# A change to a kernel

A Trainium2 kernel in raw Bass. Each change is traced through the code before it is run; then its result is given, and at the end why.

## The inputs

From the reference program:

~~~python
kernel_name = 'mk_hybrid_d1_jaxref_r8_94b945'
~~~

The reference program's inputs, by name, type and shape:

~~~text
L0_attn_a_x: float32 [4, 1024, 128]
L0_attn_a_Wq: float32 [128, 16, 64]
L0_attn_a_Wk: float32 [128, 16, 64]
L0_attn_a_Wv: float32 [128, 16, 64]
L0_attn_a_Wo: float32 [16, 64, 128]
L0_attn_a_proj: float32 [64, 64]
L0_attn_a_W1: float32 [128, 512]
L0_attn_a_b1: float32 [512]
L0_attn_a_W2: float32 [512, 128]
L0_attn_a_b2: float32 [128]
L0_attn_a_ln1_g: float32 [128]
L0_attn_a_ln1_b: float32 [128]
L0_attn_a_ln2_g: float32 [128]
L0_attn_a_ln2_b: float32 [128]
L0_attn_b_Wq: float32 [128, 128]
L0_attn_b_Wk: float32 [128, 128]
L0_attn_b_Wv: float32 [128, 128]
L0_attn_b_Wo: float32 [128, 128]
L0_attn_b_bo: float32 [128]
L0_ffn_router_w: float32 [160, 128]
L0_ffn_expert_bias: float32 [160]
L0_ffn_w_gate: float32 [160, 64, 128]
L0_ffn_w_down: float32 [160, 128, 64]
L0_ffn_w_gate_shared: float32 [64, 128]
L0_ffn_w_down_shared: float32 [128, 64]
~~~

## The kernel

This version passes the check below. Parts that the changes do not touch are left out, as marked.

~~~python
import itertools
from contextlib import ExitStack
import concourse.bass as bass
import numpy as np
from concourse import mybir
F32 = mybir.dt.float32
BF16 = mybir.dt.bfloat16
I32 = mybir.dt.int32
ALU = mybir.AluOpType
ACT = mybir.ActivationFunctionType
AX = mybir.AxisListType
P = 128
BATCH, SEQ, DM = 4, 1024, 128
TOKENS = BATCH * SEQ
TILES = TOKENS // P
TPB = SEQ // P
HALF = 512
HA, DH, MF = 16, 64, 64
PAIRS = HA // 2
HD = HA * DH
DFF = 512
FFC = DFF // P
# ... lines 23 to 33 left out
EXPERTS, TOPK, INTER = 160, 8, 64
ROUTED_SCALE = 2.5
HALVES = 2
# ... lines 37 to 47 left out
HALF_SLOTS = HALF_GROUPS * GROUP_SLOTS
# ... lines 49 to 66 left out
ZERO_FILLS = 13
# ... lines 68 to 72 left out
class Memory:
# ... lines 74 to 82 left out
    def sbuf(self, name, shape, dtype=F32, side=None):
        return self.ctx.enter_context(self.nc.sbuf_tensor(f"{self.stage}_{name}", shape, dtype, side=side))
    def psum(self, name, shape, dtype=F32):
        return self.ctx.enter_context(self.nc.psum_tensor(f"{self.stage}_{name}", shape, dtype))
    def sem(self, name):
        self.sems.append(self.nc.alloc_semaphore(name=f"{self.stage}_{name}"))
        return self.sems[-1]
    def block(self):
        return self.ctx.enter_context(self.nc.Block())
def bc(ap, n):
    return ap.unsqueeze(2).to_broadcast([ap.shape[0], ap.shape[1], n])
def rsqrt(nc, out, var, eps, guess, half):
# ... lines 95 to 99 left out
    for _ in range(3):
        dve.drain()
        dve.tensor_tensor(guess, out, out, ALU.mult)
        dve.drain()
        dve.tensor_tensor(guess, guess, half, ALU.mult)
# ... lines 105 to 117 stand in the diff
    F.w1, F.w2 = m.sbuf("w1", [P, DFF]), m.sbuf("w2", [P, FFC, DM])
    F.b1, F.b2 = m.sbuf("b1", [P, FFC]), m.sbuf("b2", [P, DM])
    F.g1, F.g2, F.o2b = (m.sbuf(n, [P, DM]) for n in ("g1", "g2", "o2b"))
    return F
# ... lines 122 to 127 stand in the diff
        proj2 = m1.sbuf("proj2", [P, P])
# ... lines 129 to 135 stand in the diff
        offset_row, sums = m1.sbuf("offset_row", [P, DM]), m1.sbuf("sums", [P, DM])
        shares = m1.sbuf("shares", [P, FFC])
        ffn_landed, ffn_summed, sums_ready, rows_added = (m1.sem(n) for n in ("ffn_landed", "ffn_summed", "sums_ready", "rows_added"))
        psT = m1.psum("psT", [P, 2, HALF])
        psF = m1.psum("psF", [P, RING_F, 2, HALF])
        x_landed = [m1.sem(f"x_landed{b}") for b in range(BATCH)]
        cleared, ident_made, zeros_made, zeroed, landed = (m1.sem(n) for n in ("cleared", "ident_made", "zeros_made", "zeroed", "landed"))
        key_landed, query_landed = m1.sem("key_landed"), m1.sem("query_landed")
        proj_landed, fold_done, folded = m1.sem("proj_landed"), m1.sem("fold_done"), m1.sem("folded")
        xn_ready, x_turned, xnT_ready, feats, taken = (m1.sem(n) for n in ("xn_ready", "x_turned", "xnT_ready", "feats", "taken"))
        row_ready, turned, one_ready, spread = m1.sem("row_ready"), m1.sem("turned"), m1.sem("one"), m1.sem("spread")
        neg_ready = m1.sem("neg_ready")
        block = m1.block()
        both = "p a n -> p (a n)"
        @block.sync
        def _(sp):
            for b in range(BATCH):
                sp.dma_start(G.x[:, b, :, :], x[b].rearrange("(t p) d -> p t d", p=P)).then_inc(x_landed[b], 16)
                if b == 0:
                    sp.dma_start(wkT[:], W["wkT"].rearrange("(c p) d -> p c d", p=P)).then_inc(key_landed, 16)
                    sp.wait_ge(zeroed, 1)
                    for h in range(2):
                        sp.dma_start(proj2[h * DH:(h + 1) * DH, h * MF:(h + 1) * MF], W["projT"]).then_inc(proj_landed, 16)
            sp.dma_start(wqT[:], W["wqT"].rearrange("(c p) d -> p c d", p=P)).then_inc(query_landed, 16)
            for dst, src in ((wq, W["wq"]), (wk, W["wk"]), (wv, W["wv"])):
                sp.dma_start(dst[:], src.rearrange("d h k -> d (h k)")).then_inc(landed, 16)
            sp.dma_start(wo[:], W["wo"].rearrange("h k o -> k h o")).then_inc(landed, 16)
            sp.dma_start(F.w1[:], W["w1"]).then_inc(ffn_landed, 16)
            sp.dma_start(F.w2[:], W["w2"].rearrange("(c p) o -> p c o", p=P)).then_inc(ffn_landed, 16)
            sp.dma_start(F.b1[:], W["b1"]).then_inc(ffn_landed, 16)
            for dst, src in ((gain1, W["ln1_g"]), (offset1, W["ln1_b"])):
                sp.dma_start(dst[:], src.unsqueeze(1)).then_inc(ffn_landed, 16)
# ... lines 168 to 177 stand in the diff
            pool.memset(proj2[:], 0.0).then_inc(zeroed, 1)
            pool.memset(G.ident[:], 0.0).then_inc(cleared, 1)
            pool.memset(G.ones[:], 1.0)
            pool.wait_ge(cleared, 1)
            pool.affine_select(out=G.ident[:], in_=G.ident[:], compare_op=ALU.not_equal, fill=1.0, base=0,
                               pattern=[[-1, P]], channel_multiplier=1).then_inc(ident_made, 1)
            pool.memset(G.zeros[:], 0.0).then_inc(zeros_made, 1)
# ... lines 185 to 192 left out
        def _(pe):
            def fold(ps, w):
                for c in range(PAIRS):
                    last = nc.tensor.matmul(ps[:, c // 4, (c % 4) * P:(c % 4 + 1) * P], w[:, c, :], proj2[:], start=True, stop=True)
                last.then_inc(fold_done, 1)
            def turn(b, u):
                pe.wait_ge(xn_ready, 2 * b + u + 1)
                if b:
                    pe.wait_ge(xnT_ready, 2 * b + u - 1)
                for t in range(4):
# ... lines 203 to 220 stand in the diff
            pe.wait_ge(ident_made, 1)
            for u in range(2):
                turn(0, u)
            for b in range(BATCH):
                features(b)
            pe.wait_ge(query_landed, 16)
# ... lines 227 to 233 stand in the diff
                last = nc.tensor.matmul(psF[:, 0, 1, 0:DM], G.ones[:], F.w2[:, c, :], start=(c == 0), stop=(c == FFC - 1))
            last.then_inc(ffn_summed, 1)
            pe.wait_ge(row_ready, 1)
            nc.tensor.transpose(psF[0:1, 1, 0, 0:P], rowmax[:], G.ident[:]).then_inc(turned, 1)
            pe.wait_ge(one_ready, 1)
            nc.tensor.matmul(psF[:, 2, 0, 0:1], G.ones[0:1, :], allmax[:], start=True, stop=True).then_inc(spread, 1)
        @block.scalar
        def _(act):
            def take_fold(w, ps):
# ... lines 243 to 252 stand in the diff
            nc.scalar.activation(shares[:], psF[:, 0, 0, 0:FFC], ACT.Copy).then_inc(sums_ready, 1)
            nc.scalar.activation(sums[:], psF[:, 0, 1, 0:DM], ACT.Copy).then_inc(sums_ready, 1)
        @block.vector
        def _(dve):
            def norm(b):
# ... lines 258 to 271 left out
                for turn in range(3):
# ... lines 273 to 278 left out
                    if turn != 1:
                        yield
                nc.vector.drain()
                for t in range(TPB):
                    last = nc.vector.tensor_scalar(G.xn[:, b, t, :], G.x[:, b, t, :], moments[:, b % 2, t, 0:1], rstd[:, t:t + 1],
                                                   ALU.subtract, ALU.mult)
                    if t % 4 == 3:
# ... lines 286 to 296 stand in the diff
            for _ in range(PIECES_FIRST):
                next(pieces)
            for b in range(BATCH):
                peaks(b)
            assert next(pieces, "done") == "done"
            nc.vector.drain()
            nc.vector.reduce_max(rowmax[:], pmax[:].rearrange("p a b -> p (a b)"), AX.X).then_inc(row_ready, 1)
            dve.wait_ge(turned, 1)
            nc.vector.reduce_max(allmax[:], psF[0:1, 1, 0, 0:P], AX.X).then_inc(one_ready, 1)
            dve.wait_ge(spread, 1)
            nc.vector.tensor_scalar(ngmax[:], psF[:, 2, 0, 0:1], -1.0, None, ALU.mult).then_inc(neg_ready, 1)
# ... lines 308 to 310 left out
def routing(nc, m, hs, hsig, xnT, stats, moments, var, half_var, rstd, picked=None, before=None, by_scalar=None):
    R = Shared()
    R.by_scalar = by_scalar
    R.hs, R.hsig, R.xnT, R.stats, R.moments, R.var, R.half_var, R.rstd = hs, hsig, xnT, stats, moments, var, half_var, rstd
    R.wr, R.bias = m.sbuf("wr", [P, EXPERTS]), m.sbuf("bias", [P, EXPERTS])
    R.wgs, R.wds = m.sbuf("wgs", [P, INTER]), m.sbuf("wds", [INTER, DM])
    R.logits = m.sbuf("logits", [P, TPB, EXPERTS])
    R.probs = m.sbuf("probs", [P, TPB, EXPERTS])
    R.beyond = m.sbuf("beyond", [P, TPB, EXPERTS]) if by_scalar else None
    R.top, R.index = (m.sbuf(n, [P, TPB, TOPK]) for n in ("top", "index"))
    R.keys = R.top
    R.key_i, R.expert_i, R.slot_i, R.low = (m.sbuf(n, [P, TPB, TOPK], I32) for n in ("key_i", "expert_i", "slot_i", "low"))
    R.at = R.key_i[:].bitcast(mybir.dt.uint32)
    R.total, R.inverse = m.sbuf("total", [P, TPB]), m.sbuf("inverse", [P, TPB])
    R.picked = m.sbuf("picked", [P, TPB, EXPERTS], BF16) if picked is None else picked
    R.before = m.sbuf("before", [P, TPB + 1, EXPERTS], BF16) if before is None else before
    R.earlier, R.ones_bf = m.sbuf("earlier", [P, P], BF16), m.sbuf("ones_bf", [P, P], BF16)
    R.column, R.extra, R.delta, R.more = (m.sbuf(n, [P, EXPERTS]) for n in ("column", "extra", "delta", "more"))
    R.number, R.number_f = m.sbuf("number", [P, OWNERS], I32), m.sbuf("number_f", [P, OWNERS])
    R.ends = m.sbuf("ends", [P, 2, EXPERTS])
    R.share = m.sbuf("share", [1, EXPERTS], BF16)
    R.owner, R.older = m.sbuf("owner", [P, OWNERS]), m.sbuf("older", [P, OWNERS])
    R.m_done, R.m_taken, R.rn_ready, R.rT_ready, R.sig_ready, R.sig_done, R.hs_ready, R.picked_ready, R.share_ready, R.owner_ready, R.placed = (
        m.sem(n) for n in ("m_done", "m_taken", "rn_ready", "rT_ready", "sig_ready", "sig_done", "hs_ready", "picked_ready", "share_ready",
                           "owner_ready", "placed"))
    R.router_landed = m.sem("router_landed")
    return R
def routing_loads(sp, W, R):
    for dst, src in ((R.wr, W["routerT"]), (R.bias, W["expert_bias"].unsqueeze(0).to_broadcast([P, EXPERTS])),
                     (R.wgs, W["w_gate_sharedT"]), (R.wds, W["w_down_sharedT"])):
        sp.dma_start(dst[:], src).then_inc(R.router_landed, 16)
def norm_pieces(nc, dve, R, x, to, ready, free=None):
# ... lines 343 to 370 left out
        last = nc.vector.tensor_scalar(to[:, t, :], x[:, t, :], moments[:, t, 0:1], rstd[:, t:t + 1], ALU.subtract, ALU.mult)
# ... lines 372 to 383 left out
def route_on_vector(nc, dve, G, S, R, p, n, take, sigmoid_here, placed_here):
    probs, logits, top, index, keys, at, total, inverse = R.probs, R.logits, R.top, R.index, R.keys, R.at, R.total, R.inverse
    key_i, expert_i, slot_i, low, picked, before, hs, hsig = R.key_i, R.expert_i, R.slot_i, R.low, R.picked, R.before, R.hs, R.hsig
# ... lines 387 to 477 left out
    count = ends[:, 1, :].bitcast(I32)
# ... lines 479 to 490 left out
    step, turn = 1, 0
    while step < EXPERTS:
# ... lines 493 to 495 left out
        step, turn = 2 * step, 1 - turn
# ... lines 497 to 626 left out
def route_on_tensor(nc, pe, G, R, p, n, use):
    m_done, xnT, wr, wgs, wds, hs, picked, before, owner = R.m_done, R.xnT, R.wr, R.wgs, R.wds, R.hs, R.picked, R.before, R.owner
    ones_bf, earlier, share = R.ones_bf, R.earlier, R.share
# ... lines 630 to 671 left out
def attn_a(nc, stage, G, A, F, N, b, W, S, scatters):
    wq, wk, wv, wqp, wkp, wo, ngmax, zero_fills = A.wq, A.wk, A.wv, A.wqp, A.wkp, A.wo, A.ngmax, A.zero_fills
# ... lines 674 to 679 left out
    TURNED, SCORED, HIDDEN, ADDED, COUNTED = range(0, 2), range(2, 5), range(5, 7), range(7, 9), 9
    RANKS = range(10, 13)
    OWNERS_AT = (2, 1)
    with Memory(nc, stage) as m:
# ... lines 684 to 686 left out
        shift = m.sbuf("shift", [P, HA])
        arg = m.sbuf("arg", [P, 2, HD])
# ... lines 689 to 700 left out
        if b:
# ... lines 702 to 712 left out
            made = m.sem("made")
        psA = m.psum("psA", [P, 2, HALF])
        psB = m.psum("psB", [P, 4, HALF])
        psC = m.psum("psC", [P, 2, HALF])
        if b:
            B = Shared()
            by_chunk = "p (c n) -> p c n"
            B.yT = ksum[:].rearrange("p (u n) -> p u n", n=HALF)
            B.low = [qe[:, 2 * u:2 * u + 2, :].rearrange("p a n -> p (a n)").rearrange(by_chunk, n=HALF) for u in range(UNITS)]
            B.high = [a[:].rearrange("p a n -> p (a n)").rearrange(by_chunk, n=HALF) for a in (prod, qsT)]
            B.own, B.y2 = (qs[:, i, :].rearrange("p (t d) -> p t d", d=DM) for i in range(2))
# ... lines 724 to 731 stand in the diff
        sums_spread, ksum_ready, vkwo_done, vkwo_ready, prod_ready, prod_taken, qs_ready, qT_done, qsT_ready, ao_done, ao_taken = (
            m.sem(n) for n in ("sums_spread", "ksum_ready", "vkwo_done", "vkwo_ready", "prod_ready", "prod_taken", "qs_ready",
                                "qT_done", "qsT_ready", "ao_done", "ao_taken"))
        block = m.block()
        heads = "p (h k) -> p h k"
        both = "p a n -> p (a n)"
        @block.vector
        def _(dve):
            xnb = G.xn[:, b, :, :]
            dash = psB[:, 0:2, :].rearrange("p a (h k) -> p (a h) k", k=MF)
            def key_square_sums(t):
                dve.wait_ge(k_halved, t + 1)
# ... lines 744 to 753 stand in the diff
            def query_argument(t):
                dve.wait_ge(q_folded, t + 1)
                nc.vector.drain()
                nc.vector.reduce_sum(shift[:], fold4[:, t % 2, :, :], AX.X).then_inc(q_diag, 1)
# ... lines 758 to 760 left out
                else:
                    dve.wait_ge(k_exp, TPB - 1 + t)
                nc.vector.tensor_tensor(arg[:, t % 2, :].rearrange(heads, k=MF), dash, bc(shift[:], MF), ALU.subtract).then_inc(q_arg, 1)
            def normalise(t):
                dve.wait_ge(prod_ready, t + 1)
                nc.vector.reduce_sum(den[:], prod[:, t % 2, :].rearrange(heads, k=MF), AX.X).then_inc(prod_taken, 1)
# ... lines 767 to 790 left out
            taken = [ADDED[0]]
# ... lines 792 to 811 left out
            dve.wait_ge(kv_tile, TPB)
            nc.vector.tensor_copy(vk[:], psC[0:DH + 1, :, :].rearrange("p a n -> p (a n)")).then_inc(kv_out, 1)
# ... lines 814 to 823 left out
            assert next(pieces, "done") == "done"
            nc.vector.drain()
            first_norm(nc, G, N, b, 0)
            add_out(TPB - 2)
# ... lines 828 to 837 stand in the diff
            nc.gpsimd.memset(eps[:], EPS_KERNEL).then_inc(cleared, 1)
            nc.gpsimd.memset(v[:, :, :, DH:], 1.0).then_inc(cleared, 1)
            def fold_squares(t):
                pool.wait_ge(q_squared, t + 1)
                if t >= 2:
                    pool.wait_ge(q_folded, t - 1)
                else:
                    pool.wait_ge(k_diag, TPB - 1 + t)
                squares = sq[:, t % 2, :].rearrange(heads, k=DH)
                nc.gpsimd.tensor_tensor(fold2[:, t % 2, :, :], squares[:, :, 0:DH // 2], squares[:, :, DH // 2:], ALU.add).then_inc(halved, 1)
# ... lines 848 to 850 left out
                nc.gpsimd.tensor_tensor(fold4[:, t % 2, :, 0:DH // 4], fold2[:, t % 2, :, 0:DH // 4], fold2[:, t % 2, :, DH // 4:], ALU.add).then_inc(q_folded, 1)
# ... lines 852 to 892 left out
        def _(pe):
            xT = G.xnT[:, b, :]
            def key(t):
                if t >= 1:
                    pe.wait_ge(k_squared, t)
# ... lines 898 to 914 stand in the diff
                pe.wait_ge(v_ready, 2 * t + 2)
                for h in heads:
                    last = nc.tensor.matmul(psC[0:DH + 1, h // 8, (h % 8) * MF:(h % 8 + 1) * MF], v[:, t % 2, h, :],
                                            kf[:, t % 2, h * MF:(h + 1) * MF], start=(t == 0 and h % 8 == 0),
                                            stop=(t == TPB - 1), skip_group_check=True)
                if heads[-1] == HA - 1:
                    last.then_inc(kv_tile, 1)
            def query(t):
                if t:
                    pe.wait_ge(q_squared, t)
                else:
                    pe.wait_ge(k_squared, TPB)
                for u in range(2):
                    last = nc.tensor.matmul(psA[:, u, :], xT[:, t * P:(t + 1) * P], wq[:, u * HALF:(u + 1) * HALF], start=True, stop=True)
                last.then_inc(q_done, 1)
            def query_dash(t):
# ... lines 931 to 937 stand in the diff
                last.then_inc(qd_done, 1)
            def spread_sums():
                pe.wait_ge(kv_out, 1)
                for u in range(2):
                    last = nc.tensor.matmul(psC[:, u, :], G.ones[DH:DH + 1, :], vk[DH:DH + 1, u * HALF:(u + 1) * HALF], start=True, stop=True)
                last.then_inc(sums_spread, 1)
            def fold_output():
                pe.wait_ge(v_ready, 2 * TPB)
# ... lines 946 to 952 left out
            def turn(t):
                pe.wait_ge(qs_ready, t + 1)
                for u in range(2):
                    if t:
                        pe.wait_ge(qsT_ready, 2 * t + u - 1)
                    else:
                        pe.wait_ge(vkwo_ready, 1)
                    if b and p % BPH and (t, u) == OWNERS_AT:
                        next(pieces)
                        pe.wait_ge(R.m_taken, len(FILLS) + 1)
                    for c in range(4):
                        last = nc.tensor.transpose(psB[:, 2 + u, c * P:(c + 1) * P], qs[:, t % 2, (4 * u + c) * P:(4 * u + c + 1) * P], G.ident[:])
                    last.then_inc(qT_done, 1)
# ... lines 966 to 985 left out
            def fill(t, place):
                if b and (t, place) in FILLS:
                    next(pieces)
            for t in range(TPB):
                fill(t, 0)
                if t:
                    values(t, 0)
                fill(t, 1)
                key(t)
                fill(t, 2)
# ... lines 996 to 1002 stand in the diff
                        pe.wait_ge(B.sums_taken, 2)
                    add_kv(t - 1, range(HA // 2))
                    fill(t, 5)
                    add_kv(t - 1, range(HA // 2, HA))
                else:
                    values(0, 0)
                    fill(t, 5)
                    values(0, 1)
                fill(t, 6)
# ... lines 1012 to 1032 left out
        def _(act):
            def square_keys(t):
                act.wait_ge(k_done, t + 1)
                if t >= 2:
                    act.wait_ge(k_halved, t - 1)
                nc.scalar.activation(sq[:, t % 2, :], psA[:].rearrange(both), ACT.Square, scale=ROOT).then_inc(k_squared, 1)
            def key_exponentials(t):
                act.wait_ge(k_arg, t + 1)
                if t:
                    act.wait_ge(kf_ready, t)
                nc.scalar.activation(kfe[:], arg[:, t % 2, :], ACT.Exp, bias=ngmax[:]).then_inc(k_exp, 1)
            def key_features(t):
                act.wait_ge(k_exp, t + 1)
                if t >= 2:
                    act.wait_ge(kv_tile, t - 1)
                nc.scalar.activation(kf[:, t % 2, :], kfe[:], ACT.Identity, bias=eps[:]).then_inc(kf_ready, 1)
            def take_values(t, u):
# ... lines 1050 to 1056 stand in the diff
                    act.wait_ge(halved, t - 1)
                else:
                    act.wait_ge(k_halved, TPB - 1 + t)
                nc.scalar.activation(sq[:, t % 2, :], psA[:].rearrange(both), ACT.Square, scale=ROOT).then_inc(q_squared, 1)
            def query_features(t):
# ... lines 1062 to 1064 left out
                nc.scalar.activation(qe[:, t % KEPT_Q, :], arg[:, t % 2, :], ACT.Exp).then_inc(q_exp, 1)
                act.wait_ge(q_exp, t + 1)
                nc.scalar.activation(qe[:, t % KEPT_Q, :], qe[:, t % KEPT_Q, :], ACT.Identity, bias=eps[:]).then_inc(q_ready, 1)
            def take_turned(t):
                for u in range(2):
                    if b and p % BPH and (t, u) == OWNERS_AT:
                        act.wait_ge(R.m_done, len(FILLS) + 1)
                        nc.scalar.activation(G.tile_expert[0:1, p // BPH, :], psB[0:1, 3, 0:DYN_TILES], ACT.Copy).then_inc(R.m_taken, 1)
                    act.wait_ge(qT_done, 2 * t + u + 1)
                    if t >= 2:
                        act.wait_ge(ao_done, t - 1)
                    nc.scalar.activation(qsT[:, t % 2, u * HALF:(u + 1) * HALF], psB[:, 2 + u, :], ACT.Copy).then_inc(qsT_ready, 1)
# ... lines 1077 to 1146 left out
def first_norm(nc, G, N, b, u, ready=None):
# ... lines 1148 to 1156 left out
    for t in tiles:
        last = nc.vector.tensor_scalar(N.y[:, t, :], rows[:, t, :], N.mv[:, t, 0:1], N.rstd[:, t:t + 1], ALU.subtract, ALU.mult)
    if ready is not None:
        last.then_inc(ready, 1)
# ... lines 1161 to 1168 stand in the diff
        if u:
            pe.wait_ge(B.y_ready, u)
        for t in range(PER):
            last = nc.tensor.transpose(B.psT[:, u, t * P:(t + 1) * P], N.y[:, PER * u + t, :], G.ident[:])
        last.then_inc(B.turned, 1)
    def up(u, c):
        if u:
# ... lines 1176 to 1187 stand in the diff
    pe.wait_ge(B.yT_ready, 1)
    for c in range(FFC):
        up(0, c)
    turn(1)
    pe.wait_ge(B.yT_ready, 2)
    for c in range(FFC):
        up(1, c)
        down(0, c)
    for c in range(FFC):
        down(1, c)
def ffn_on_scalar(nc, act, F, B):
    def take_turned(u):
        act.wait_ge(B.turned, u + 1)
        nc.scalar.activation(B.yT[:, u, :], B.psT[:, u, :], ACT.Copy).then_inc(B.yT_ready, 1)
    def squash(u, c):
        act.wait_ge(B.up_done, FFC * u + c + 1)
        nc.scalar.activation(B.low[u][:, c, :], B.psH[:, c, :], ACT.Exp, bias=F.b1[:, c:c + 1]).then_inc(B.exp_done, 1)
        nc.scalar.activation(B.high[u][:, c, :], B.psH[:, c, :], ACT.Relu, bias=F.b1[:, c:c + 1]).then_inc(B.up_taken, 1)
# ... lines 1206 to 1212 left out
def ffn_on_gpsimd(nc, pool, G, F, N, b, B, send):
    x, own = G.x[:, b, :, :], B.own
    nc.gpsimd.tensor_tensor(x, x, F.o2b[:].unsqueeze(1).to_broadcast([P, TPB, DM]), ALU.add).then_inc(B.x_ready, 1)
    for u in range(UNITS):
# ... lines 1217 to 1219 left out
        if u:
            pool.wait_ge(B.y_ready, u)
        nc.gpsimd.tensor_tensor(own[:, here, :], N.y[:, here, :], F.g1[:].unsqueeze(1).to_broadcast([P, PER, DM]), ALU.mult).then_inc(B.scaled, 1)
        pool.wait_ge(B.scaled, u + 1)
        nc.gpsimd.tensor_tensor(own[:, here, :], own[:, here, :], F.b2[:].unsqueeze(1).to_broadcast([P, PER, DM]), ALU.add).then_inc(B.own_ready, 1)
def ffn_limits(nc, dve, G, N, b, B):
    first_norm(nc, G, N, b, 1, B.y_ready)
# ... lines 1227 to 1233 stand in the diff
    dve.wait_ge(B.own_ready, u + 1)
    dve.wait_ge(B.down_done, u + 1)
    nc.vector.tensor_tensor(rows[:, here, :], B.own[:, here, :], B.psY[:, u, :].rearrange("p (t d) -> p t d", d=DM), ALU.add).then_inc(B.sums_taken, 1)
    nc.vector.drain()
# ... lines 1238 to 1251 left out
    for turn in range(3):
# ... lines 1253 to 1270 left out
def ffn_a(nc, stage, G, F, N, b, send, loads):
    with Memory(nc, stage) as m:
        B = Shared()
        B.yT = m.sbuf("yT", [P, UNITS, HALF])
        low, high = m.sbuf("low", [P, UNITS, FFC, HALF]), m.sbuf("high", [P, UNITS, FFC, HALF])
        B.low, B.high = ([a[:, u, :, :] for u in range(UNITS)] for a in (low, high))
        B.own, B.y2 = (m.sbuf(n, [P, TPB, DM]) for n in ("own", "y2"))
        B.psT = m.psum("psT", [P, UNITS, HALF])
        B.psH = m.psum("psH", [P, FFC, HALF])
        B.psY = m.psum("psY", [P, UNITS, HALF])
# ... lines 1281 to 1311 left out
class Scatter:
    def __init__(self, nc, G, S, h, rows):
        self.nc, self.G, self.S, self.h, self.rows, self.sent = nc, G, S, h, rows, 0
# ... lines 1315 to 1318 left out
    def __call__(self, count):
        count = min(count, self.upto - self.sent)
# ... lines 1321 to 1327 left out
    def __init__(self, nc, G, m, first, tiles, ring=RING, by_row=False):
        self.nc, self.G, self.first, self.tiles, self.ring, self.asked = nc, G, first, tiles, ring, 0
# ... lines 1330 to 1390 left out
        self.turn, self.score, self.up, self.down, self.count, self.rank, self.owner = turn, score, up, down, count, rank, owner
# ... lines 1392 to 1403 left out
def experts(nc, stage, G, W, S, scatter, last_batch, beside, out=None):
    h_last, first_tile, tiles, xn, xn_free = last_batch
    assert tiles == TPB and first_tile == TPB and h_last == HALVES - 1
    with Memory(nc, stage) as m:
        rows = m.sbuf("rows", [P, DEEP, TURNS, DM])
        xT = m.sbuf("xT", [P, 2, HALF])
# ... lines 1410 to 1414 left out
        psY = m.psum("psY", [P, 2, 2, HALF])
# ... lines 1416 to 1422 left out
        x_turned, xT_ready, staged, up_done, hT_ready, down_done, y_ready, out_stored = (m.sem(n) for n in (
# ... lines 1424 to 1428 left out
        xnT = carve(TPB * P)
# ... lines 1430 to 1432 left out
        picked, before = carve(TPB, EXPERTS, dtype=BF16), carve(TPB + 1, EXPERTS, dtype=BF16)
        wr, bias, wgs, wds = carve(EXPERTS), carve(EXPERTS), carve(INTER), carve(DM)[0:INTER, :]
        earlier, ones_bf = carve(P, dtype=BF16), carve(P, dtype=BF16)
        column = carve(EXPERTS)
        top, index, keys = carve(TPB, TOPK), carve(TPB, TOPK), carve(TPB, TOPK)
        at = carve(TPB, TOPK, dtype=mybir.dt.uint32)
        key_i, expert_i, slot_i, low = (m.sbuf(n, [P, TPB, TOPK], I32) for n in ("key_i", "expert_i", "slot_i", "low"))
# ... lines 1440 to 1453 left out
        made, share_ready, xn_ready, turned, xnT_ready, logits_done, logits_taken, probs_ready, picked_ready, counted, count_taken = (
# ... lines 1455 to 1539 left out
        def _(pe):
# ... lines 1541 to 1566 left out
            def down(n):
# ... lines 1568 to 1573 left out
                for j in range(GROUP):
                    part, turn = inner(j), j // 2
# ... lines 1576 to 1604 left out
            def count():
# ... lines 1606 to 1699 left out
        def _(dve):
# ... lines 1701 to 1714 left out
            def add_bias():
                dve.wait_ge(router_landed, 32)
                dve.wait_ge(logits_done, 1)
                for tiles_here, ps in score_tiles:
                    count = tiles_here.stop - tiles_here.start
# ... lines 1720 to 1752 left out
            def plan():
                count = spare.bitcast(I32)
# ... lines 1755 to 1781 left out
            def find_places():
# ... lines 1783 to 1786 left out
                for tiles_here, within in rank_tiles:
                    count = tiles_here.stop - tiles_here.start
# ... lines 1789 to 1879 left out
def layer_b(nc, stage, G, W, S, gather, scatters):
    SCALE = float(1.0 / np.sqrt(WB))
    HG = 4
    GB = HB // HG
    LAST = BATCH - 1
    QT = SEQ // P
# ... lines 1886 to 1923 left out
    taken, routed_at, sigmoid_at = set(), {}, {}
# ... lines 1925 to 1930 left out
    with Memory(nc, stage) as m:
# ... lines 1932 to 1944 left out
        xn, xnT = m.sbuf("xn", [P, TPB, DM]), m.sbuf("xnT", [P, SEQ])
        wq, wk, wv, wo, bo = (m.sbuf(n, [P, DM]) for n in ("wq", "wk", "wv", "wo", "bo"))
# ... lines 1947 to 1953 left out
        R = routing(nc, m, hs, hsig, xnT, stats, moments, var, half_var, rstd)
# ... lines 1955 to 1957 left out
        made, ones_made, ones_stored, ones_landed, v_room, v_ready, slot_done, qkv_landed, wo_landed = (
# ... lines 1959 to 1969 left out
        def _(dve):
# ... lines 1971 to 1981 left out
            def project(b):
# ... lines 1983 to 1990 left out
                for n in range(2):
                    for u in range(2):
                        cols = slice(u * HALF, (u + 1) * HALF)
                        high, mid, tail = (parts[:, n, i, cols] for i in range(3))
# ... lines 1995 to 2048 left out
            def split(g):
                turned = taking()[0:HG * QT, 0:P]
                high, mid, tail = (negp[:, g % 2, i, :] for i in range(3))
# ... lines 2052 to 2058 left out
            def context(g, half):
                turned = taking().rearrange("p (t h w) -> p t h w", t=4, h=HG)
# ... lines 2061 to 2112 left out
        def _(pe):
# ... lines 2114 to 2169 left out
            def scores(b, g, e, pair):
                half, kt, q0 = STEPS[e]
                for h in (2 * pair, 2 * pair + 1):
# ... lines 2173 to 2175 left out
                    last = nc.tensor.matmul(psE[:, j % BANKS, q0:HALF], kS[g][0:STACK + 3, h, kt * P:(kt + 1) * P],
                                            qS[g][0:STACK + 3, h, half * HALF + q0:(half + 1) * HALF], start=True, stop=not diagonal,
                                            skip_group_check=diagonal)
                    if diagonal:
                        last = nc.tensor.matmul(psE[:, j % BANKS, q0:q0 + P], mask_q[:], ident_bf[:], start=False, stop=True,
                                                skip_group_check=True)
# ... lines 2182 to 2281 left out
        def _(pool):
            def values(b, g):
                heads = slice(g * HG, (g + 1) * HG)
                nc.gpsimd.tensor_copy(vb[:, :, heads, 0:WB], v[:, :, heads, :]).then_inc(v_ready, 1)
            def transfers(step):
# ... lines 2287 to 2290 left out
                for p in range(BATCH - 1):
                    scatter, upto = scatters[p // BPH], TPB * TOPK * (p % BPH + 1)
                    if left and scatter.sent < upto and step >= routed_at[p]:
                        pool.wait_ge(R.placed, p + 1)
                        count = min(left, upto - scatter.sent)
# ... lines 2296 to 2332 left out
        def _(sp):
# ... lines 2334 to 2339 left out
            def load(b, g):
                heads, cols = slice(g * HG, (g + 1) * HG), slice(b * SEQ, (b + 1) * SEQ)
# ... lines 2342 to 2384 left out
def build(nc, A, out):
    G, W = Shared(), A
    with Memory(nc, "g") as g, Memory(nc, "r") as right:
        G.x = g.sbuf("x", [P, BATCH, TPB, DM])
        G.ident = g.sbuf("ident", [P, P])
        G.ones = g.sbuf("ones", [P, P])
        G.w8 = g.sbuf("w8", [P, TILES, TOPK])
        G.place = g.sbuf("place", [P, TILES, TOPK], I32)
        G.tile_expert = g.sbuf("tile_expert", [1, HALVES, DYN_TILES], I32)
        G.xs = [g.sbuf("xs0", [P, TPH, DM])]
        G.zeros = G.xs[0][:].rearrange("p t d -> p (t d)")
        G.slots_in, G.slots_out = ([nc.dram_tensor(f"{n}{i}", [HALF_SLOTS, DM], F32, kind="Internal").ap() for i in range(HALVES)]
# ... lines 2397 to 2402 stand in the diff
            s.scattered = [g.sem(f"{stage}_scattered{i}") for i in range(BATCH)]
            s.weights_landed = [g.sem(f"{stage}_weights_landed{i}") for i in range(CHUNKS)]
        def keep_plan(old):
            G.picked_before = old.sbuf("picked_before", [P, EXPERTS], BF16)
            G.old_delta, G.old_extra = (old.sbuf(n, [P, EXPERTS]) for n in ("old_delta", "old_extra"))
            G.old_owner, G.old_tiles = old.sbuf("old_owner", [P, OWNERS]), old.sbuf("old_tiles", [P, 1])
        with Memory(nc, "o") as old:
            keep_plan(old)
            with Memory(nc, "a0") as a:
                G.xn = a.sbuf("xn", [P, BATCH, TPB, DM])
# ... lines 2413 to 2415 left out
                scatters = [Scatter(nc, G, S["m"], h, rows) for h in range(HALVES)]
                def part(b):
                    first = TPB * (b % BPH)
                    return b // BPH, first, TPB, rows[:, first:first + TPB, :], (
# ... lines 2420 to 2426 stand in the diff
                        assert b < 2 or scatters[(b - 2) // BPH].sent >= TPB * TOPK * ((b - 2) % BPH + 1)
                    send = scatters[(BATCH - 2) // BPH]
                G.xs.append(right.sbuf("xs1", [P, TPH, DM], side="right"))
                G.wgd = nc.alloc_sbuf_tensor_at("wgd", [P, EXPERTS, INTER + DM], F32, offset=nc.sbuf_top - 4 * EXPERTS * (INTER + DM))
                half_wgd = [P, EXPERTS // 2, INTER + DM]
                with Memory(nc, "w1") as w1:
                    w1.sbuf("wgd_second_part", half_wgd, side="right")
                    ffn_a(nc, "f3_", G, F, N, BATCH - 1, send, expert_loads(G, W, S["m"], range(CHUNKS // 2, CHUNKS)))
# ... lines 2435 to 2449 left out
def kernel(**inputs):
# ... lines 2451 to 2471 left out
    A = {n: nc.dram_tensor(f"in_{n}", v.shape, mybir.dt.from_np(v.dtype), kind="ExternalInput").ap() for n, v in arrays.items()}
# ... lines 2473 to 2476 left out
~~~

## The check

Each version is built for the chip and then run in the instruction-level simulator with its race detector on. The run must end, and the outputs must be finite and agree with the reference within bounds. A version can fail by a data race, a semaphore race, a deadlock, NaN or inf, wrong values, a read of memory that it has not written, or a refusal by the build. The simulator fills memory that was never written with NaN and refuses most reads of bytes that still belong to an earlier tile. The race detector takes semaphore waits and drains, with what follows from them, as order. Queue order serves between TensorE's matmuls and transposes, except in the row-tile case below; on another engine it does not order a compute instruction's write after an earlier compute instruction's read, whatever the distance. It also counts as data races, when nothing orders them, two engines on one PSUM bank and 32-partition quadrant, reads included; two matmuls from different row tiles of one tiling mode into one bank and quadrant; and two Pool instructions in which different Q7 cores both read or both write the same 16 partitions, the cores being counted from each operand's start partition. A wait on an engine's compute instruction covers its earlier compute instructions. Most reads of SBUF or PSUM bytes last written under another tensor's name are refused, padding included.

## Change 1, to the kernel above

~~~diff
--- before.py
+++ after.py
@@ -105,13 +105,18 @@
         dve.drain()
         dve.scalar_tensor_tensor(out, guess, 1.5, out, ALU.add, ALU.mult)
     dve.drain()
-def attn_a_weights(nc, m):
+def attn_a_weights(nc, m, G):
     A = Shared()
     A.wq, A.wk, A.wv = (m.sbuf(n, [P, HD]) for n in ("wq", "wk", "wv"))
     A.wqp, A.wkp = (m.sbuf(n, [P, PAIRS, P]) for n in ("wqp", "wkp"))
     A.wo = m.sbuf("wo", [DH, HA, DM])
     A.ngmax = m.sbuf("ngmax", [P, 1])
     A.zero_fills = m.sem("zero_fills")
+    fills = iter([slots.rearrange("(n p j) d -> n p (j d)", n=ZERO_FILLS, p=P)[n] for slots in G.slots_in for n in range(ZERO_FILLS)])
+    def fill_zeros(sp, count):
+        for fill in itertools.islice(fills, count):
+            sp.dma_start(fill, G.zeros[:]).then_inc(A.zero_fills, 16)
+    A.fill_zeros = fill_zeros
     return A
 def ffn_a_weights(m):
     F = Shared()
@@ -122,6 +127,7 @@
 def key_maximum(nc, G, W, A, F, x):
     wq, wk, wv, wqp, wkp, wo, ngmax, zero_fills = A.wq, A.wk, A.wv, A.wqp, A.wkp, A.wo, A.ngmax, A.zero_fills
     RING_F = 3
+    KEPT_F = 4
     TURNS_AT = (5, 6)
     PIECES_FIRST = 4
     with Memory(nc, "a1") as m1:
@@ -129,7 +135,9 @@
         wqT, wkT = (m1.sbuf(n, [P, PAIRS, DM]) for n in ("wqT", "wkT"))
         stats, moments = m1.sbuf("stats", [P, 2, TPB, 6]), m1.sbuf("moments", [P, 2, TPB, 2])
         var, half, rstd = (m1.sbuf(n, [P, TPB]) for n in ("var", "half", "rstd"))
-        pmax = m1.sbuf("pmax", [P, BATCH, PAIRS])
+        pmax = m1.sbuf("pmax", [P, BATCH, TPB])
+        dashes = m1.sbuf("dashes", [P, KEPT_F, HD])
+        kept, copied = [m1.sem(f"kept{i}") for i in range(KEPT_F)], m1.sem("copied")
         rowmax = m1.sbuf("rowmax", [P, 1])
         allmax = m1.sbuf("allmax", [1, 1])
         gain1, offset1 = m1.sbuf("gain1", [P, 1]), m1.sbuf("offset1", [P, 1])
@@ -168,10 +176,13 @@
             for dst, src in ((F.g1, W["ln1_g"]), (offset_row, W["ln1_b"]), (F.b2, W["b2"]), (F.g2, W["ln2_g"]), (F.o2b, W["ln2_b"])):
                 sp.dma_start(dst[:], src.unsqueeze(0).to_broadcast([P, DM])).then_inc(ffn_landed, 16)
             sp.wait_ge(zeros_made, 1)
-            for slots in G.slots_in:
-                fill = slots.rearrange("(n p j) d -> n p (j d)", n=ZERO_FILLS, p=P)
-                for n in range(ZERO_FILLS):
-                    sp.dma_start(fill[n], G.zeros[:]).then_inc(zero_fills, 16)
+            for n in range(TILES):
+                sp.wait_ge(copied, n + 1)
+                sp.dma_start(G.key_dash[n], dashes[:, n % KEPT_F, :]).then_inc(kept[n % KEPT_F], 16)
+                if n % 4 == 3:
+                    A.fill_zeros(sp, 1)
+            for k in kept:
+                sp.wait_ge(k, 16 * TILES // KEPT_F)
             sp.wait_ge(landed, 64)
         @block.gpsimd
         def _(pool):
@@ -203,18 +214,21 @@
                     last = nc.tensor.transpose(psT[:, u, t * P:(t + 1) * P], G.xn[:, b, 4 * u + t, :], G.ident[:])
                 last.then_inc(x_turned, 1)
             def features(b):
-                pe.wait_ge(xnT_ready, 2 * b + 2)
-                for c in range(PAIRS):
-                    n = PAIRS * b + c
+                for t in range(TPB):
+                    n = TPB * b + t
+                    if t % 4 == 0:
+                        pe.wait_ge(xnT_ready, 2 * b + t // 4 + 1)
                     if n >= RING_F:
                         pe.wait_ge(taken, n - RING_F + 1)
+                        pe.wait_ge(copied, n - RING_F + 1)
                     else:
                         pe.wait_ge(folded, 1)
                     for u in range(2):
-                        last = nc.tensor.matmul(psF[:, n % RING_F, u, :], wkp[:, c, :], G.xnT[:, b, u * HALF:(u + 1) * HALF], start=True, stop=True)
+                        last = nc.tensor.matmul(psF[:, n % RING_F, u, :], G.xnT[:, b, t * P:(t + 1) * P],
+                                                wkp[:, 4 * u:4 * u + 4, :].rearrange("p c m -> p (c m)"), start=True, stop=True)
                     last.then_inc(feats, 1)
-                    if b + 1 < BATCH and c in TURNS_AT:
-                        turn(b + 1, TURNS_AT.index(c))
+                    if b + 1 < BATCH and t in TURNS_AT:
+                        turn(b + 1, TURNS_AT.index(t))
             pe.wait_ge(key_landed, 16)
             pe.wait_ge(proj_landed, 32)
             fold(psF[:, 0, :, :], wkT)
@@ -227,7 +241,8 @@
             pe.wait_ge(xnT_ready, 2 * BATCH)
             fold(psT, wqT)
             pe.wait_ge(ffn_landed, 160)
-            pe.wait_ge(taken, PAIRS * BATCH - 1)
+            pe.wait_ge(taken, TILES - 1)
+            pe.wait_ge(copied, TILES - 1)
             for c in range(FFC):
                 nc.tensor.matmul(psF[:, 0, 0, c:c + 1], F.w1[:, c * P:(c + 1) * P], offset1[:], start=True, stop=True)
             for c in range(FFC):
@@ -243,10 +258,19 @@
                 nc.scalar.activation(w[:].rearrange("p c m -> p (c m)"), ps.rearrange(both), ACT.Copy, scale=DN).then_inc(folded, 1)
             act.wait_ge(fold_done, 1)
             take_fold(wkp, psF[:, 0, :, :])
-            for b in range(BATCH):
-                for u in range(2):
-                    act.wait_ge(x_turned, 2 * b + u + 1)
-                    nc.scalar.activation(G.xnT[:, b, u * HALF:(u + 1) * HALF], psT[:, u, :], ACT.Copy).then_inc(xnT_ready, 1)
+            def take_turned(b, u):
+                act.wait_ge(x_turned, 2 * b + u + 1)
+                nc.scalar.activation(G.xnT[:, b, u * HALF:(u + 1) * HALF], psT[:, u, :], ACT.Copy).then_inc(xnT_ready, 1)
+            for u in range(2):
+                take_turned(0, u)
+            for n in range(TILES):
+                b, t = divmod(n, TPB)
+                act.wait_ge(feats, n + 1)
+                if n >= KEPT_F:
+                    act.wait_ge(kept[n % KEPT_F], 16 * (n // KEPT_F))
+                nc.scalar.activation(dashes[:, n % KEPT_F, :], psF[:, n % RING_F, :, :].rearrange(both), ACT.Copy).then_inc(copied, 1)
+                if b + 1 < BATCH and t in TURNS_AT:
+                    take_turned(b + 1, TURNS_AT.index(t))
             act.wait_ge(fold_done, 2)
             take_fold(wqp, psT[:])
             act.wait_ge(ffn_summed, 1)
@@ -286,11 +310,11 @@
                         last.then_inc(xn_ready, 1)
                         yield
             def peaks(b):
-                for c in range(PAIRS):
-                    n = PAIRS * b + c
+                for t in range(TPB):
+                    n = TPB * b + t
                     next(pieces, None)
                     dve.wait_ge(feats, n + 1)
-                    nc.vector.reduce_max(pmax[:, b, c:c + 1], psF[:, n % RING_F, :, :].rearrange(both), AX.X).then_inc(taken, 1)
+                    nc.vector.reduce_max(pmax[:, b, t:t + 1], psF[:, n % RING_F, :, :].rearrange(both), AX.X).then_inc(taken, 1)
             for _ in norm(0):
                 pass
             pieces = itertools.chain.from_iterable(norm(b) for b in range(1, BATCH))
@@ -724,8 +748,9 @@
             B.psT, B.psH, B.psY = psA, psB, psC
             ffn_signals(m, B)
         cleared = m.sem("cleared")
-        k_done, kd_done, v_done, k_squared, k_halved, k_diag, k_arg, k_exp, kf_ready, v_ready, kv_tile, kv_out = (
-            m.sem(n) for n in ("k_done", "kd_done", "v_done", "k_squared", "k_halved", "k_diag", "k_arg", "k_exp", "kf_ready",
+        kd_landed = [m.sem(f"kd_landed{i}") for i in range(2)]
+        k_done, v_done, k_squared, k_halved, k_diag, k_arg, k_exp, kf_ready, v_ready, kv_tile, kv_out = (
+            m.sem(n) for n in ("k_done", "v_done", "k_squared", "k_halved", "k_diag", "k_arg", "k_exp", "kf_ready",
                                 "v_ready", "kv_tile", "kv_out"))
         q_done, qd_done, q_squared, halved, q_folded, q_diag, q_arg, q_exp, q_ready = (m.sem(n) for n in (
             "q_done", "qd_done", "q_squared", "halved", "q_folded", "q_diag", "q_arg", "q_exp", "q_ready"))
@@ -744,10 +769,9 @@
                 nc.vector.reduce_sum(shift[:], fold2[:, t % 2, :, :], AX.X).then_inc(k_diag, 1)
                 nc.vector.drain()
             def key_argument(t):
-                dve.wait_ge(kd_done, t + 1)
-                if t >= 2:
-                    dve.wait_ge(k_exp, t - 1)
-                nc.vector.tensor_tensor(arg[:, t % 2, :].rearrange(heads, k=MF), dash, bc(shift[:], MF), ALU.subtract).then_inc(k_arg, 1)
+                dve.wait_ge(kd_landed[t % 2], 16 * (t // 2 + 1))
+                argument = arg[:, t % 2, :].rearrange(heads, k=MF)
+                nc.vector.tensor_tensor(argument, argument, bc(shift[:], MF), ALU.subtract).then_inc(k_arg, 1)
             def query_peak(t):
                 dve.wait_ge(qd_done, t + 1)
                 nc.vector.reduce_max(fold4[:, t % 2, :, DH // 4], dash, AX.X)
@@ -828,10 +852,18 @@
             add_out(TPB - 1)
         @block.sync
         def _(sp):
+            for t in range(TPB):
+                if t >= 2:
+                    sp.wait_ge(k_exp, t - 1)
+                sp.dma_start(arg[:, t % 2, :], G.key_dash[TPB * b + t]).then_inc(kd_landed[t % 2], 16)
+                if b == 0:
+                    A.fill_zeros(sp, 1)
+                elif t == 1:
+                    routing_loads(sp, W, R)
             if b == 0:
+                A.fill_zeros(sp, HALVES * ZERO_FILLS)
                 sp.wait_ge(zero_fills, 16 * HALVES * ZERO_FILLS)
             else:
-                routing_loads(sp, W, R)
                 sp.wait_ge(R.router_landed, 64)
         @block.gpsimd
         def _(pool):
@@ -898,17 +930,10 @@
                 for w in range(2):
                     last = nc.tensor.matmul(psA[:, w, :], xT[:, t * P:(t + 1) * P], wk[:, w * HALF:(w + 1) * HALF], start=True, stop=True)
                 last.then_inc(k_done, 1)
-            def key_dash(t):
+            def values(t, u):
                 if t >= 1:
-                    pe.wait_ge(k_arg, t)
-                for u in range(2):
-                    last = nc.tensor.matmul(psB[:, u, :], xT[:, t * P:(t + 1) * P], wkp[:, 4 * u:4 * u + 4, :].rearrange("p c m -> p (c m)"),
-                                            start=True, stop=True)
-                last.then_inc(kd_done, 1)
-            def values(t, u):
-                if t + u >= 1:
-                    pe.wait_ge(v_ready, 2 * t + u)
-                nc.tensor.matmul(psB[:, 2, :], xT[:, t * P:(t + 1) * P], wv[:, u * HALF:(u + 1) * HALF],
+                    pe.wait_ge(v_ready, 2 * t + u - 1)
+                nc.tensor.matmul(psB[:, u, :], xT[:, t * P:(t + 1) * P], wv[:, u * HALF:(u + 1) * HALF],
                                  start=True, stop=True).then_inc(v_done, 1)
             def add_kv(t, heads):
                 pe.wait_ge(kf_ready, t + 1)
@@ -931,7 +956,7 @@
                 if t:
                     pe.wait_ge(q_arg, t)
                 else:
-                    pe.wait_ge(k_arg, TPB)
+                    pe.wait_ge(v_ready, 2 * TPB)
                 for u in range(2):
                     last = nc.tensor.matmul(psB[:, u, :], xT[:, t * P:(t + 1) * P], wqp[:, 4 * u:4 * u + 4, :].rearrange("p c m -> p (c m)"),
                                             start=True, stop=True)
@@ -996,7 +1021,6 @@
                 if t:
                     values(t, 1)
                 fill(t, 3)
-                key_dash(t)
                 fill(t, 4)
                 if t:
                     if t == 1 and b:
@@ -1050,7 +1074,7 @@
                 act.wait_ge(v_done, 2 * t + u + 1)
                 if u == 0 and t >= 2:
                     act.wait_ge(kv_tile, t - 1)
-                nc.scalar.activation(v[:, t % 2, 8 * u:8 * u + 8, 0:DH], psB[:, 2, :].rearrange(heads, k=DH), ACT.Copy).then_inc(v_ready, 1)
+                nc.scalar.activation(v[:, t % 2, 8 * u:8 * u + 8, 0:DH], psB[:, u, :].rearrange(heads, k=DH), ACT.Copy).then_inc(v_ready, 1)
             def square_queries(t):
                 act.wait_ge(q_done, t + 1)
                 if t >= 2:
@@ -1161,8 +1185,8 @@
 UNITS = 2
 PER = TPB // UNITS
 def ffn_signals(m, B):
-    B.y_ready, B.turned, B.yT_ready, B.up_done, B.exp_done, B.up_taken, B.low_ready, B.down_done, B.scaled, B.own_ready, B.x_ready, B.sums_taken = (
-        m.sem(n) for n in ("y_ready", "turned", "yT_ready", "up_done", "exp_done", "up_taken", "low_ready", "down_done", "scaled",
+    B.y_ready, B.turned, B.yT_ready, B.up_done, B.exp_done, B.up_taken, B.elu_ready, B.down_done, B.scaled, B.own_ready, B.x_ready, B.sums_taken = (
+        m.sem(n) for n in ("y_ready", "turned", "yT_ready", "up_done", "exp_done", "up_taken", "elu_ready", "down_done", "scaled",
                            "own_ready", "x_ready", "sums_taken"))
 def ffn_on_tensor(nc, pe, G, F, N, B):
     def turn(u):
@@ -1176,12 +1200,10 @@
             pe.wait_ge(B.up_taken, FFC * (u - 1) + c + 1)
         nc.tensor.matmul(B.psH[:, c, :], F.w1[:, c * P:(c + 1) * P], B.yT[:, u, :], start=True, stop=True).then_inc(B.up_done, 1)
     def down(u, c):
-        for part, ready in ((B.high, B.up_taken), (B.low, B.low_ready)):
-            pe.wait_ge(ready, FFC * u + c + 1)
-            for t in range(PER):
-                last = nc.tensor.matmul(B.psY[:, u, t * DM:(t + 1) * DM], part[u][:, c, t * P:(t + 1) * P], F.w2[:, c, :],
-                                        start=(c == 0 and part is B.high and t == 0), stop=(c == FFC - 1 and part is B.low),
-                                        skip_group_check=True)
+        pe.wait_ge(B.elu_ready, FFC * u + c + 1)
+        for t in range(PER):
+            last = nc.tensor.matmul(B.psY[:, u, t * DM:(t + 1) * DM], B.low[u][:, c, t * P:(t + 1) * P], F.w2[:, c, :],
+                                    start=(c == 0 and t == 0), stop=(c == FFC - 1), skip_group_check=True)
         if c == FFC - 1:
             last.then_inc(B.down_done, 1)
     turn(0)
@@ -1227,7 +1249,9 @@
     for u in range(UNITS):
         for c in range(FFC):
             dve.wait_ge(B.exp_done, FFC * u + c + 1)
-            nc.vector.tensor_scalar(B.low[u][:, c, :], B.low[u][:, c, :], 1.0, None, ALU.min).then_inc(B.low_ready, 1)
+            dve.wait_ge(B.up_taken, FFC * u + c + 1)
+            nc.vector.scalar_tensor_tensor(B.low[u][:, c, :], B.low[u][:, c, :], 1.0, B.high[u][:, c, :],
+                                           ALU.min, ALU.add).then_inc(B.elu_ready, 1)
 def ffn_finish(nc, dve, G, F, N, b, B, u):
     here, tiles = slice(PER * u, PER * (u + 1)), range(PER * u, PER * (u + 1))
     rows, y2, stats, mv, rstd, var, half = G.xn[:, b, :, :], B.y2, N.stats, N.mv, N.rstd[:, here], N.var[:, here], N.half[:, here]
@@ -2397,6 +2421,7 @@
                                    for n in ("slots_in", "slots_out"))
         G.q_parts, G.k_parts = (nc.dram_tensor(n, [parts * P, TOKENS], BF16, kind="Internal").ap()
                                 for n, parts in (("q_parts", 3), ("k_parts", 5)))
+        G.key_dash = nc.dram_tensor("key_dash", [TILES, P, HD], F32, kind="Internal").ap()
         G.one_rows = nc.dram_tensor("one_rows", [3 * HB, SEQ], BF16, kind="Internal").ap()
         S = {stage: Shared() for stage in "mn"}
         for stage, s in S.items():
@@ -2420,7 +2445,7 @@
                         (S["m"].scattered[b - BPH], 16 * TOPK * TPB) if b >= BPH else None)
                 with Memory(nc, "a") as aw:
                     G.xnT = aw.sbuf("xnT", [P, BATCH, SEQ])
-                    weights = attn_a_weights(nc, aw)
+                    weights = attn_a_weights(nc, aw, G)
                     key_maximum(nc, G, W, weights, F, A["x"])
                     for b in range(BATCH):
                         attn_a(nc, f"a{b}_", G, weights, F, N, b, W, S["m"], scatters)
~~~

### Trace

1. Hunks in the diff's order.
- `attn_a_weights` gains `fill_zeros`, a function that draws from an iterator over the zero fills of `G.slots_in` and sends them on semaphore `zero_fills`.
- `key_maximum`: `KEPT_F = 4`, buffer `dashes` [P, 4, 1024], semaphores `kept0..3` and `copied`; `pmax` stays [P, 4, 8], its last index now the token tile.
- sync: 32 stores of `dashes` slots to `G.key_dash`, with a fill after every fourth.
- tensor: `features` goes per token tile with operands swapped, and waits on `taken` and `copied`.
- scalar: 32 copies of `psF` to `dashes`, with `take_turned` in between.
- vector: `peaks` goes per tile.
- `attn_a`: `kd_landed` replaces `kd_done`; `arg` is filled by DMA and shifted in place; `key_dash` matmuls are removed; values move from `psB` bank 2 to banks 0 and 1.
- FFN: `low_ready` becomes `elu_ready`; min and add are joined on Vector, and `down` does one matmul set.
- `build`: DRAM tensor `key_dash` [32, P, 1024] and the new argument.

2. Fill counting. There are 2 × 13 = 26 fills. `key_maximum` sends one at n = 3, 7, ..., 31, which is 8. `attn_a` with b = 0 sends 8 more, then `A.fill_zeros(sp, HALVES * ZERO_FILLS)` takes the remaining 10 through `islice`. The wait is 16 × 26 = 416, which equals the total. Counts agree, and `G.zeros` was awaited by `sp.wait_ge(zeros_made, 1)`.

3. Shapes in `features`. Stationary is `G.xnT[:, b, t*P:(t+1)*P]`, [128, 128]; moving is four chunks of `wkp`, [128, 512]; output is one bank, 512 fp32. This is legal. `psF` slot n % 3 has two banks. For t = 0 the wait is `2*b + 1`, for t = 4 it is `2*b + 2`, which covers the half being read.

4. Does the new interleaving on Scalar lock up? At n = 5 the PE issues feats 6 and then `turn(1, 0)`, needing `xn_ready` 3 and `xnT_ready` 1. Scalar copies n = 5, then waits `x_turned` 3. Vector proceeds through its pieces once feats come, and the PE needs only `taken` and `copied` at n - 2 for tile n. At n = 8 the wait `xnT_ready` 3 is met by `take_turned(1, 0)`, issued after copy 5. No cycle in the printed waits; how many pieces Vector needs lies in lines left out, but the placement of `next(pieces, None)` is unaltered.

5. `dashes` slots. Copy n = 4 waits `kept[0]` ≥ 16, the store of n = 0. Store n = 4 is issued only after copy 4, so no second increment can meet the first wait. The last, n = 31, waits `kept[3]` ≥ 16 × 7 = 112. At the end each `kept` reaches 128, as awaited. This ring is ordered.

6. Two readers of one `psF` slot. Scalar: `act.wait_ge(feats, n + 1)` then `activation(dashes[...], psF[:, n % RING_F, :, :]...)`. Vector: `dve.wait_ge(feats, n + 1)` then `reduce_max(pmax[...], psF[:, n % RING_F, :, :]...)`. Both touch both banks of the slot on all four quadrants. The Trainium skill, on PSUM, states that any two of the three engines on one bank and quadrant at once raise a collision, a Scalar read against a Vector read included, with wrong data for the readers. Is anything between them?

7. Trip n = 0. `feats` reaches 1 and both waits open. Scalar waits for nothing more, since `kept` starts only at n = 4. Vector may have a norm piece first through `next(pieces, None)`, which delays but does not order: no wait on `copied` appears in `peaks`, and `copied` is a new name, so the unchanged lines of `norm` cannot hold it. Scalar never waits on `taken`.

8. Middle trip n = 10 (slot 1). The PE waits `taken` 8 and `copied` 8, so its write is safe against both readers of tile 7. Then feats 11 opens both. `kept[2]` ≥ 32 orders Scalar only behind the store of tile 6, and that store hangs on `copied`, not on `taken` 11. Through the PE, feats 11 is behind `taken` 8, never behind `taken` 11. The two reads stay unordered.

9. Last trip n = 31 (slot 1). The same: the pieces are probably exhausted, so Vector's read follows the feats wait directly, and Scalar's does too unless the store of tile 27 delays it. So every tile's pair of reads is unordered, on banks the check counts reads included. Before the change Scalar touched `psF` only in the fold and the FFN sums, away from the peaks. This is a data race on every schedule.

10. `attn_a` key path. The DMA for t = 2 into `arg` slot 0 waits `k_exp` ≥ 1, after the exponential read that slot; `k_arg` precedes it. `kd_landed[0]` is awaited at 16, 32, 48, 64 and one DMA is in flight per semaphore. Ordered.

11. Values. Trip (t, u) reuses bank u last read by take (t-1, u), number 2t + u - 1, which is `pe.wait_ge(v_ready, 2 * t + u - 1)`. `query_dash(0)` waits all 16. The removed `k_arg` waits guarded dash reads of PSUM that no longer exist; whether they also helped order rewrites of `shift` depends partly on lines left out.

12. FFN. `scalar_tensor_tensor` waits both `exp_done` and `up_taken`, so `high` is written before being added; min(exp, 1) + relu is the former pair summed, and `down` starts with c = 0, t = 0. Values match the old sum.

13. Space. `dashes` adds 16 KiB and `G.key_dash` is in DRAM; the full total is not printed, though the visible stage leaves wide room.

14. Weighing. The pair of Scalar and Vector reads on one `psF` slot is met at the first tile, in `key_maximum`, ahead of anything in `attn_a`, and no printed line orders it. The race detector is expected to stop there with a PSUM bank conflict.

Verdict before the run: it fails with a data race (chance of passing: 4 in 100).

### Result

The version failed with a data race.

~~~text
PsumBankConflict: PSUM bank conflict (core 0): DVE READ(a1_psF) and the earlier Activation READ(a1_psF) both use PSUM bank 2, partitions 0-31, and nothing orders them: the earlier instruction is Activation instruction #4 and engine DVE is only synchronized with Activation instructions through #2.
Prior Instruction I-396 : ACT Activation wait:S[a1_feats]>=1 out=[dt.float32@a1_dashes_set:[[4096, 128], [1, 1024]]] in=[dt.float32@a1_psF_set:[[3072, 128], [1, 1024]], 0, 1, 0] func=ActivationFunctionType.Copy  update:S[a1_copied]++1
Current Instruction I-598 : DVE TensorReduce wait:S[a1_feats]>=1 out=[dt.float32@a1_pmax_set:[[32, 128], [1, 1]]] in=[dt.float32@a1_psF_set:[[3072, 128], [1, 1024]]] op=AluOpType.max axis=AxisListType.X  update:S[a1_taken]++1
~~~

## Trying a fix

Steps 6 and 7 found it: I-396 (Activation #4) and I-598 read a1_psF bank 2 at a1_feats >= 1, DVE being synchronized only through #2. Vector must wait for `copied`; this also orders copy 31 before the later transpose into slot 1, which a Scalar-side wait on `taken` would not.

~~~diff
--- before.py
+++ after.py
@@ -315,4 +315,5 @@
                     next(pieces, None)
                     dve.wait_ge(feats, n + 1)
+                    dve.wait_ge(copied, n + 1)
                     nc.vector.reduce_max(pmax[:, b, t:t + 1], psF[:, n % RING_F, :, :].rearrange(both), AX.X).then_inc(taken, 1)
             for _ in norm(0):
~~~

Each `reduce_max` now follows the copy of its tile, so no slot has two readers at once. The wait sits after `next(pieces, None)`, and the copy of tile 6 needs `turn(1, 0)` just as feats 7 already does, so no cycle appears. The stores wait only on `copied`. Risk remains in what the first fault hid: `shift` rewrites in `attn_a` and left-out users of `psB`. Chance of passing: 77 in 100.

The patched version passed the check.

The run confirms that the waits lock up nowhere in the simulator and that the risks in `attn_a` did not come about; the patched version was not run on a chip. The patch cures the fault and gives up the overlap of a tile's two reads. One wording is false: the stores do not wait only on `copied`, since `sp.wait_ge(zeros_made, 1)` also precedes them. "No cycle appears" rested partly on left-out `norm` lines.

## Why change 1 failed

The rule that decides the case stands in the check and on the Trainium skill's PSUM page: two engines on one bank and 32-partition quadrant conflict unless something orders them, reads included. Before the change Vector alone read the feature products in `psF`, and Scalar touched `psF` only in the fold and the FFN sums.

A chip would be harmed where the reads overlap: `PSUM_COLLISION` and wrong data. This kernel on a chip: not run.

The trace in hindsight. The forecast was right; steps 6 and 7 decide it. Step 4 rests partly on left-out `norm` lines, step 11 on left-out lines for `shift`, and step 13's "wide room" is a guess. The patched version keeps all of those hunks and adds one wait, so its pass settles these doubts for the simulator.

The trace missed a related gap: `pe.wait_ge(copied, TILES - 1)` leaves Scalar's copy of tile 31 (slot 31 % 3 = 1) unordered with the later transpose into `psF[0:1, 1, 0, 0:P]`, whose `row_ready` wait follows only Vector. In the patched version `row_ready` comes after Vector's wait for `copied` 32, which orders the two. That failure was not run alone.

To carry over. When a change adds a second engine reading the same PSUM banks and quadrants, check that the two readers are ordered with each other, not only each with the writer, and that later writers there are ordered after the last read of both, directly or through another wait.
